# A change to a kernel

A Trainium2 kernel in Tile. Each change is traced through the code before it is run; then its result is given, and at the end why.

## The inputs

From the reference program:

~~~python
kernel_name = 'mk_recurrent_d2_jaxref_r8_923da4'
~~~

The reference program's inputs, by name, type and shape:

~~~text
L0_attn_x: float32 [16, 256, 128]
L0_attn_conv_w: float32 [128, 1, 4]
L0_attn_conv_b: float32 [128]
L0_attn_W_r: float32 [128, 128]
L0_attn_b_r: float32 [128]
L0_attn_W_i: float32 [128, 128]
L0_attn_b_i: float32 [128]
L0_attn_log_a: float32 [128]
L0_attn_W_out: float32 [128, 128]
L0_attn_gamma: float32 [128]
L0_ffn_ln1_g: float32 [128]
L0_ffn_ln1_b: float32 [128]
L0_ffn_w_qkv: float32 [128, 384]
L0_ffn_b_qkv: float32 [384]
L0_ffn_w_o: float32 [128, 128]
L0_ffn_b_o: float32 [128]
L0_ffn_ln2_g: float32 [128]
L0_ffn_ln2_b: float32 [128]
L0_ffn_gate_w: float32 [128, 8]
L0_ffn_gate_b: float32 [8]
L0_ffn_W1: float32 [8, 128, 512]
L0_ffn_b1: float32 [8, 512]
L0_ffn_W2: float32 [8, 512, 128]
L0_ffn_b2: float32 [8, 128]
L1_attn_qkv_w: float32 [384, 128]
L1_attn_q_norm_w: float32 [8]
L1_attn_q_norm_b: float32 [8]
L1_attn_k_norm_w: float32 [8]
L1_attn_k_norm_b: float32 [8]
L1_attn_proj_w: float32 [128, 128]
L1_attn_proj_b: float32 [128]
L1_ffn_w_gate: float32 [352, 128]
L1_ffn_w_up: float32 [352, 128]
L1_ffn_w_down: float32 [128, 352]
~~~

## The kernel

This version passes the check below. Parts that the changes do not touch are left out, as marked.

~~~python
from contextlib import ExitStack
import numpy as np
import concourse.bass as bass
import concourse.tile as tile
from concourse import mybir
from concourse._compat import with_exitstack
from concourse.masks import make_identity, make_upper_triangular
F32 = mybir.dt.float32
F32R = mybir.dt.float32r
U32 = mybir.dt.uint32
I32 = mybir.dt.int32
AF = mybir.ActivationFunctionType
# ... lines 13 to 16 left out
P = 128
D = 128
B = 16
L = 256
NTOK = B * L
TB = 512
SEQS = [1, 1] + [2] * 6 + [1, 1]
# ... lines 24 to 29 left out
E = 8
DFF = 512
NFC = DFF // P
GTILES = [2 * n // P + E - 1 for n in GTOK]
MAXT = max(GTILES)
NXN, NX2, NX1, NON, NVX = 4, 2, 2, 3, 4
# ... lines 36 to 41 left out
V_QNW, V_QNB, V_KNW, V_KNB, V_BV = 14, 15, 16, 17, 18
V_B1 = 19
NV = V_B1 + E * NFC
R_GAMMA, R_BO, R_PB, R_GB, R_IOTA = 0, 128, 256, 384, 392
NR = 400
# ... lines 47 to 52 stand in the diff
    tc: tile.TileContext,
    x: bass.AP,
    vecs: bass.AP,
    rows: bass.AP,
    wmat: bass.AP,
    w1: bass.AP,
    w2: bass.AP,
    b2: bass.AP,
    wgu: bass.AP,
# ... lines 62 to 68 stand in the diff
    p3 = ctx.enter_context(tc.tile_pool(name="p3", bufs=3))
    sm = ctx.enter_context(tc.tile_pool(name="sm", bufs=3))
    dram = ctx.enter_context(tc.tile_pool(name="dram", bufs=1, space=bass.MemoryType.DRAM))
    psum = ctx.enter_context(tc.tile_pool(name="psum", bufs=8, space=bass.MemoryType.PSUM))
# ... lines 73 to 79 stand in the diff
        return ap.rearrange("p (t d) -> p t d", d=D)
    def tok(name, tag, nt, bufs=1):
        return tiles(buf(name, tag, nt * D, bufs))
    def tmp(name, n=TB, dtype=F32):
        return buf(name, "tmp", n, 11, dtype)
    def ttok(name, nt):
        return tiles(tmp(name, nt * D))
    def load_x(i, name):
        nt, _, tb = dims(i)
# ... lines 89 to 124 left out
    def bc(ap, k):
        return ap.unsqueeze(2).to_broadcast([ap.shape[0], ap.shape[1], k])
    def bt(ap, k):
        return ap.unsqueeze(1).to_broadcast([ap.shape[0], k, ap.shape[1]])
# ... lines 129 to 135 left out
    def inv_sqrt(dst, src, mul, eps):
        nc.gpsimd.tensor_scalar(dst, src, mul, eps, ALU.mult, ALU.add)
        nc.gpsimd.tensor_tensor(dst, dst, neghalf.to_broadcast(list(dst.shape)), ALU.pow)
    def normalize(dst, src, eps, name):
        nt = src.shape[1]
        st = sm.tile([P, nt, 6], F32, tag="st", name=f"st_{name}")
        mv = sm.tile([P, nt, 2], F32, tag="mv", name=f"mv_{name}")
        rstd = sm.tile([P, nt], F32, tag="rstd", name=f"rstd_{name}")
        for t in range(nt):
            nc.vector.bn_stats(st[:, t, :], src[:, t, :])
# ... lines 146 to 157 stand in the diff
        for t in range(nt):
            nc.tensor.transpose(pt[:, t * P : (t + 1) * P], src[:, t, :], ident)
        return pt
    def fp4(src, n, name, parts=P, twice=False):
# ... lines 162 to 168 left out
        pin(nc.vector.tensor_reduce(am, blocks(src), AX.X, ALU.max, apply_absolute_value=True))
        nc.vector.tensor_scalar(am, am, 1.0 / 6.0, 2e-12 if twice else 1e-12, ALU.mult, ALU.max)
        nc.vector.tensor_scalar(rs, am, 1.0 + 2.0**-22, None, ALU.mult)
        nc.vector.reciprocal(rs, rs)
# ... lines 173 to 185 stand in the diff
    b2hi = sm.tile([16, D], F32R, tag="b2hi", name="b2hi", bufs=1)
    b2p = cp.tile([16, D], F32R, name="b2p")
    def load_experts():
# ... lines 189 to 198 stand in the diff
    z = v(V_LOGA)
    nc.scalar.activation(la[:, 0:1], z, AF.Abs)
    nc.scalar.activation(la[:, 0:1], la[:, 0:1], AF.Exp, scale=-1.0)
    nc.vector.tensor_scalar(la[:, 1:2], la[:, 0:1], 1.0, None, ALU.add)
    nc.vector.tensor_scalar(la[:, 2:3], la[:, 1:2], 1.0, None, ALU.subtract)
    nc.vector.tensor_sub(la[:, 2:3], la[:, 0:1], la[:, 2:3])
    nc.vector.reciprocal(la[:, 3:4], la[:, 1:2])
    nc.vector.tensor_mul(la[:, 2:3], la[:, 2:3], la[:, 3:4])
    nc.scalar.activation(la[:, 4:5], la[:, 1:2], AF.Ln)
# ... lines 208 to 222 left out
    nc.vector.tensor_copy(bvb, v(V_BV).to_broadcast([P, D]))
    pbo = bank("pbo")
# ... lines 225 to 234 left out
    raw_gu = p1.tile([P, 2, 4, D], F32, tag="qk", name="raw_gu")[:88]
    def load_gate():
        for a in range(2):
            wq = yield from fp4(raw_gu[:, a].rearrange("p n k -> p (n k)"), 4 * D, f"wgu{a}", parts=88)
            pt = bank(f"ptw{a}")
# ... lines 240 to 244 left out
        raw_d = p1.tile([P, I1], F32, tag="qk", name="raw_d")
        nc.gpsimd.dma_start(out=raw_d, in_=wdn)
        wq = yield from fp4(raw_d, I1, "wdn")
        pt = bank("ptwd")
# ... lines 249 to 251 left out
    vxs = [cp.tile([P, TB // P, H * 24], F32, name=f"vx{k}") for k in range(NVX)]
# ... lines 253 to 256 left out
    qds = [dram.tile([4, P, TB], F32, name=f"qd{k}") for k in range(4)]
    kds = [dram.tile([4, P, TB], F32, name=f"kd{k}") for k in range(4)]
    def fill_operands(ds):
# ... lines 260 to 262 left out
        for d in ds:
            for src in (zero, one)[: 1 + (any(d is k for k in kds))]:
                pin(
                    nc.sync.dma_start(
                        out=d.rearrange("j (g r) t -> r (j g) t", g=4)[KS : KS + src.shape[0]],
# ... lines 268 to 274 left out
    def fill_slots():
        zero = tmp("zeros")
        nc.gpsimd.memset(zero, 0.0)
        for k in range(2):
            n = GTOK[k] * E * D // P
            have = 0
            for end in (n, E * max(GTOK[k::2]) * D // P):
                if end > have:
                    dst = hsl[k][have * P // D : end * P // D].rearrange("(p n) d -> p (n d)", p=P)
# ... lines 284 to 298 stand in the diff
        nt, ns, tb = dims(i)
        xn = xns[i]
        pt = transposed(xn, f"x{i}")
        ptv = pt.rearrange("p (s l) -> p s l", s=ns)
        xT = tmp(f"xT{i}", tb)
        xTv = xT.rearrange("p (s l) -> p s l", s=ns)
        nc.scalar.copy(xT, pt)
# ... lines 306 to 317 stand in the diff
            nc.tensor.matmul(pg, wm[:, w0 : w0 + P], xc, start=True, stop=True)
            gt = tmp(f"gate_{nm}{i}", tb)
            nc.scalar.activation(gt, pg, AF.Tanh, bias=sv[:, k : k + 1], scale=0.5)
# ... lines 321 to 340 stand in the diff
                po[:, t, :], hs[:, t * P : (t + 1) * P], wm[:, W_OUT : W_OUT + P], start=True, stop=True
            )
        sq = ttok(f"sq{i}", nt)
        ms = sm.tile([P, 4], F32, tag="ms", name=f"ms{i}")[:, :nt]
# ... lines 345 to 351 stand in the diff
                s0[:, t, :],
                po[:, t, :],
                ms[:, t : t + 1],
                row[:, R_GAMMA : R_GAMMA + D],
                ALU.mult,
# ... lines 357 to 363 stand in the diff
        for nm, (hi, lo), d, order in (
            ("Q", parts[0], qds[2 * lay + i % 2], (0, 0, 1)),
            ("K", parts[1], kds[2 * lay + i % 2], (0, 1, 0)),
        ):
# ... lines 368 to 385 stand in the diff
        yield from normalize(hp, xn, 1e-5, f"b{i}")
# ... lines 387 to 393 stand in the diff
            nc.tensor.matmul(
                pq, wm[:, W_QKV + k * P : W_QKV + (k + 1) * P], hT, start=True, stop=True
            )
            hi = tmp(f"{nm}hi{i}", tb, F32R)
            lo = tmp(f"{nm}lo{i}", tb, F32R)
# ... lines 399 to 407 stand in the diff
                pv[:, t, :],
                hT[:, t * P : (t + 1) * P],
                wm[:, W_QKV + 2 * P : W_QKV + 3 * P],
                start=True,
                stop=True,
            )
        nc.scalar.copy(
# ... lines 415 to 423 stand in the diff
        for jp in range(2):
            for qc in range(2):
                for g in range(4):
                    r = 32 * g
                    ps = bank(f"ps{nm_}{qc}{jp}{g}").rearrange("p (j k) -> p j k", j=2)
                    for jj in range(2):
                        j = 2 * jp + jj
                        nc.tensor.matmul(
                            ps[:, jj, :],
                            QA[r : r + KS, j, qc * P : (qc + 1) * P],
                            KA[r : r + KS, j, :],
                            start=True,
                            stop=True,
                        )
                    h = 8 * jp + g
# ... lines 439 to 453 stand in the diff
        nmT = sm.tile([2 * H, L], F32R, tag="nmT", name=f"nmT{nm_}", bufs=2)
        nc.scalar.copy(nmT, pn.bitcast(F32))
        nd = dram.tile([2, 4, 4, L], F32, tag="nd", name=f"nd{nm_}", bufs=3)
# ... lines 457 to 466 stand in the diff
        if s == 0:
            ons[lay, i] = tok(f"on{lay}_{i}", "on", dims(i)[0], NON)
        po = bank(f"po{nm_}").rearrange("p (b q) -> p b q", b=2)
        ee = {}
        def weights(h):
            j, r = h // 4, 32 * (h % 4)
            ps = bank(f"pst{nm_}{h}").rearrange("p (c q) -> p c q", c=2)
# ... lines 474 to 481 left out
            ee[h] = p1.tile([P, 2, L], F32, tag="ee", name=f"ee{nm_}{h}", bufs=6)
            nc.scalar.activation(ee[h], ps, AF.Exp)
        def sums(b, jj, kc):
            for gg in range(4):
                h = 8 * b + 2 * gg + jj
                c = 48 * (h // 2) + 16 * jj
                nc.tensor.matmul(
                    po[32 * gg : 32 * gg + 32, b, :],
                    vx[:, 2 * s + kc, c : c + 32],
                    ee[h][:, kc, :],
                    start=(jj == 0 and kc == 0),
                    stop=(jj == 1 and kc == 1),
                )
        for b in range(2):
# ... lines 496 to 511 stand in the diff
                nc.tensor.transpose(pq[:, c, b, :], oTs[:, b, c * P : (c + 1) * P], ident)
        pqv = pq.rearrange("p c b (h m) -> p (c b h) m", m=16)
        rd = sm.tile([P, 2 * H], F32, tag="rd", name=f"rd{nm_}", bufs=2)
        nc.vector.reciprocal(rd, pqv[:, :, DK])
        nc.vector.tensor_tensor(
            ons[lay, i][:, 2 * s : 2 * s + 2, :].rearrange("p t (h d) -> p (t h) d", d=DK),
            pqv[:, :, :DK],
# ... lines 519 to 533 stand in the diff
            nc.tensor.matmul(
                po[:, t, :], oT[:, t * P : (t + 1) * P], wm[:, w0 : w0 + P], start=True, stop=True
            )
        return po
    def finish_0(i):
        nt, ns, tb = dims(i)
        x2 = x2s[i] = tok(f"x2{i}", "x2", nt, NX2)
        padd(x2, xns[i], bt(bo, nt))
# ... lines 542 to 555 stand in the diff
        padd(g1, g1, x1s.pop(i))
        nc.sync.dma_start(
            out=out[o : o + tb, :].rearrange("(t p) d -> p t d", p=P), in_=g1
        )
        tell("out", i)
    def prepare_2(i):
        nt, ns, tb = dims(i)
        g = GROUP[i]
        x2 = x2s.pop(i)
        hp = ttok(f"h2p{i}", nt)
        yield from normalize(hp, x2, 1e-5, f"c{i}")
# ... lines 567 to 573 stand in the diff
                pl[:, t, :], h2T[:, t * P : (t + 1) * P], wm[:, W_GATE : W_GATE + E], start=True, stop=True
# ... lines 575 to 581 stand in the diff
            nc.vector.max(m8[:, t, :], lg[:, t, :])
            nc.vector.max_index(i8[:, t, :], m8[:, t, :], lg[:, t, :])
        top = sm.tile([P, 2, 4], F32, tag="top", name=f"top{i}")[:, :, :nt]
        nc.vector.tensor_copy(top.rearrange("p k t -> p t k"), i8[:, :, 0:2])
# ... lines 586 to 595 left out
        else:
            nc.vector.tensor_copy(sofar[:, 0], counts.pop(g).bitcast(F32))
        for t in range(nt):
            nc.vector.tensor_tensor(
# ... lines 600 to 606 stand in the diff
        nc.tensor.matmul(pe[:, nt], onesr, sofar[:, nt], start=True, stop=True)
        at = sm.tile([P, 5, E], F32, tag="at", name=f"at{i}")[:, : nt + 1]
        nc.vector.tensor_tensor(at[:, :nt], pe[:, :nt], bt(room(g), nt), ALU.add)
        nc.vector.tensor_copy(at[:, nt], pe[:, nt])
        pk = sm.tile([P, 2, 4, E], F32, tag="pk", name=f"pk{i}")[:, :, :nt]
        for k in range(2):
            nc.vector.tensor_tensor(pk[:, k], oh[:, k], at[:, :nt], ALU.mult)
# ... lines 614 to 617 left out
        for t in range(nt):
            for k in range(2):
                put = nc.gpsimd.indirect_dma_start(
                    out=hsl[g % 2][: E * GTOK[g]],
                    out_offset=bass.IndirectOffsetOnAxis(ap=slot[:, k, t : t + 1], axis=0),
                    in_=hp[:, t, :],
                    in_offset=None,
                )
# ... lines 626 to 638 stand in the diff
        routes[i] = oh, pos, gw
        if i == GROUPS[g][-1]:
            assign(g, at[:, nt])
    rooms, jobs, puts = {}, {}, {}
    def room(g):
        n = GTOK[g]
        if n not in rooms:
            rooms[n] = cp.tile([P, E], F32, name=f"room{n}")
            nc.vector.tensor_scalar(rooms[n], row[:, R_IOTA : R_IOTA + E], float(n), None, ALU.mult)
        return rooms[n]
    def assign(g, cnt):
# ... lines 650 to 657 left out
        nc.vector.tensor_scalar(left, tiles_, -float(P), float(GTOK[g]), ALU.mult, ALU.add)
        shift = sm.tile([P, E], F32, tag="shift", name=f"shift{g}", bufs=2)
        nc.vector.scalar_tensor_tensor(shift, base, float(P), room(g), ALU.mult, ALU.subtract)
# ... lines 661 to 667 left out
        nc.vector.scalar_tensor_tensor(rw, num[:, 1 : 1 + n], float(P), rw, ALU.mult, ALU.add)
        at = sm.tile([P, 3, MAXT + 1], I32, tag="job", name=f"job{g}", bufs=2)[:, :, :n]
        nc.vector.tensor_scalar(at[:, 0], rw, float(E * GTOK[g] - P), None, ALU.min)
        nc.vector.tensor_scalar(at[:, 1], ex, float(P), None, ALU.mult)
        nc.vector.tensor_scalar(at[:, 2], ex, float(DFF), None, ALU.mult)
        oh16 = sm.tile([16, MAXT], F32R, tag="oh16", name=f"oh16{g}", bufs=2)[:, :n]
        nc.vector.tensor_scalar(oh16, ex[:16], low[:, 0:1], None, ALU.is_equal)
# ... lines 675 to 678 left out
        for j in range(0, n, 16):
            m = min(16, n - j)
            pr = tmp(f"pr{g}_{j}", m * NFC * E).rearrange("p (j c e) -> p j c e", c=NFC, e=E)
            pmul(
                pr,
                ohe[:, j : j + m].unsqueeze(2).to_broadcast([P, m, NFC, E]),
                b1v.unsqueeze(1).to_broadcast([P, m, NFC, E]),
# ... lines 686 to 692 stand in the diff
            ap, engines=(engine,), min_val=0, max_val=top, skip_runtime_bounds_check_because=clamped
        )[1]
    def experts(g):
        n = GTILES[g]
        job, oh16, bias, _ = jobs[g]
        w1f = w1.rearrange("e p f -> (e p) f")
        w2f = w2s.rearrange("p e c d -> p (e c d)")
        raws, hTs, w1s, hids, offs, wregs = {}, {}, {}, {}, {}, {}
        def load_rows(c):
# ... lines 702 to 704 left out
            raws[c] = hr = tiles(buf(f"hr{g}_{c}", "hr", m * P, 2))
            for q in range(m):
                get = nc.sync.dma_start(out=hr[:, q, :], in_=hsl[g % 2][bass.ds(rr[q], P), :])
                for put in puts[g]:
                    tc.add_manual_dep(get.ins, put, SYNC)
        def load_w1(j):
            w1s[j] = buf(f"w1t{g}_{j}", "w1t", DFF, W1BUFS)
            nc.sync.dma_start(out=w1s[j], in_=w1f[bass.ds(wregs[j // 4][j % 4], P), :])
        def split_rows(c):
            hr = raws.pop(c)
            m = hr.shape[1] * P
            pt = transposed(hr, f"hs{g}_{c}")
            hTs[c] = hT = buf(f"hsT{g}_{c}", "hsT", m, 2)
            nc.scalar.activation(hT, pt, AF.Identity, bias=v(V_LN2B), scale=v(V_LN2G))
            offs[c] = regs(job[0:1, 2, 4 * c : 4 * c + m // P], ENG.PE, (E - 1) * DFF)
# ... lines 720 to 733 stand in the diff
                wt = w1s.pop(j)
                hids[j] = p1.tile([P, NFC, P], F32, tag="hid", name=f"hid{g}_{j}", bufs=3)
                for fc in range(NFC):
                    nc.tensor.matmul(
                        ph[:, fc, :],
                        wt[:, fc * P : (fc + 1) * P],
                        hTs[c][:, q * P : (q + 1) * P],
                        start=True,
                        stop=True,
                    )
                for fc in range(NFC):
# ... lines 745 to 765 stand in the diff
                    po[:, q % 2, :],
                    hid[:, fc, :],
                    w2f[:, bass.ds(offs[c][q] + fc * D, D)],
                    start=False,
# ... lines 770 to 785 stand in the diff
        oh, pos, gw = routes.pop(i)
        shift = jobs[g][3]
        pk = sm.tile([P, 2 * 4, E], F32, tag="pk", name=f"pk2{i}")[:, : 2 * nt]
        for k in range(2):
# ... lines 790 to 800 left out
                    in_=osl[g % 2][: P * GTILES[g]],
                    in_offset=bass.IndirectOffsetOnAxis(ap=row_[:, k, t : t + 1], axis=0),
                )
        xb = load_x(i, "xr")
# ... lines 805 to 811 stand in the diff
            for t in range(nt):
# ... lines 813 to 826 stand in the diff
        xn1 = xn1s[i] = tok(f"xn1{i}", "xn1", nt)
        yield from normalize(xn1, x1, 1e-5, f"d{i}")
        tell("xn1", i)
# ... lines 830 to 837 stand in the diff
        for t in range(nt):
            pq = bank(f"pqkv{i}_{t}")[:, : 3 * D]
            nc.tensor.matmul(
                pq, xnT[:, t * P : (t + 1) * P], wm[:, W_QKV1 : W_QKV1 + 3 * D], start=True, stop=True
            )
            nc.scalar.copy(qk[:, t, :], pq[:, : 2 * D])
            nc.scalar.activation(sqs[t // 2][:, t % 2], pq[:, : 2 * D], AF.Square)
            nc.scalar.copy(
# ... lines 846 to 856 stand in the diff
                sq.rearrange("p t (h d) -> p (t h) d", d=DK),
                AX.X,
# ... lines 859 to 877 stand in the diff
        nc.vector.tensor_reduce(km, kf.rearrange("p (s l) -> p s l", s=ns), AX.X, ALU.add)
        nc.vector.tensor_scalar(km, km, 1.0 / L, None, ALU.mult)
        for s in range(ns):
            sl = slice(s * L, (s + 1) * L)
# ... lines 882 to 885 left out
    def feed_forward(i):
        nt, ns, tb = dims(i)
        xn1 = xn1s.pop(i)
        xq = yield from fp4(xn1.rearrange("p t d -> p (t d)"), tb, f"x{i}")
        tell("xq", i)
# ... lines 891 to 897 stand in the diff
            hh = p1.tile([P, 2, I1], F32, tag="hh", name=f"hh{i}_{t2}")
            for tt in range(2):
                t = 2 * t2 + tt
                pu = [bank(f"pu{i}_{t}{a}")[:, :I1] for a in range(2)]
                for a in range(2):
                    nc.tensor.matmul(
                        pu[a],
                        xqT[:, t * P : (t + 1) * P],
                        wguT[:, a * I1 : (a + 1) * I1],
                        start=True,
# ... lines 908 to 917 stand in the diff
                pt = bank(f"pth{i}_{t}")[:, : 3 * P].rearrange("p (c q) -> p c q", c=3)
                hqT = p1.tile([P, 3, P], F32, tag="hqT", name=f"hqT{i}_{t}", bufs=2)
                for c, (k0, kn) in enumerate(CH):
# ... lines 921 to 975 stand in the diff
        (lay, i) for n in range(NBLK + AHEAD) for lay, i in ((0, n), (1, n - AHEAD)) if 0 <= i < NBLK
    ]
    units = [(lay, i, s) for lay, i in order for s in range(SEQS[i])]
    spawn(chain(*(largest(*u) for u in units)))
# ... lines 980 to 995 stand in the diff
    def loaded(lay, i):
        return [("ops", lay, i, SEQS[i] - 1)] if 0 <= i < NBLK else []
    for i in range(NBLK):
        seqs = range(SEQS[i])
        g = GROUP[i]
        spawn(
            prepare_0(i),
            prio=2,
            keys=after("s0", i - NXN) + loaded(0, i - 2) + ([("qk", 0, i - 1)] if i else []),
        )
        spawn(recurrence(i), prio=1, keys=after("s0", i - 1) + [("ops", 0, i, 0)])
        spawn(
            prepare_2(i),
            prio=2,
            keys=after("h2", i - 1) + ([("moe", g - 2)] if g > 1 else []) + [("x2", i), ("fill", g % 2)],
        )
        spawn(finish_0(i), prio=2, keys=after("h2", i - NX2) + [("on", 0, i, s) for s in seqs])
        spawn(add_gate(i), prio=1, keys=after("out", i - NX1) + after("x1", i - 1) + [("moe", g), ("s0", i)])
        spawn(prepare_1(i), prio=2, keys=after("xq", i - 1) + loaded(1, i - 2) + [("x1", i)])
        spawn(
            feed_forward(i), prio=2, keys=after("g1", i - 1) + [("xn1", i), ("qk", 1, i), ("gate",)]
        )
        spawn(finish_1(i), prio=2, keys=[("g1", i)] + [("on", 1, i, s) for s in seqs])
    fill_operands(qds[:1] + kds[:1])
    spawn(load_rest(), keys=[("ops", 0, 0, 0)])
# ... lines 1021 to 1027 stand in the diff
    n = {k: np.asarray(a) for k, a in inputs.items()}
    l0 = {k[8:]: a for k, a in n.items() if k.startswith("L0_attn_")}
    f0 = {k[7:]: a for k, a in n.items() if k.startswith("L0_ffn_")}
    l1 = {k[8:]: a for k, a in n.items() if k.startswith("L1_attn_")}
    f1 = {k[7:]: a for k, a in n.items() if k.startswith("L1_ffn_")}
    shape = l0["x"].shape
    def col(a):
        return a.reshape(-1, 1)
    vecs = np.concatenate(
        [
# ... lines 1038 to 1048 left out
            col(np.tile(l1["q_norm_w"], H)),
            col(np.tile(l1["q_norm_b"], H)),
            col(np.tile(l1["k_norm_w"], H)),
            col(np.tile(l1["k_norm_b"], H)),
# ... lines 1053 to 1057 left out
    rows = np.concatenate(
        [l0["gamma"], f0["b_o"], l1["proj_b"], f0["gate_b"], np.arange(E, dtype=np.float32)]
    )
    wmat = np.concatenate(
# ... lines 1062 to 1073 left out
    arrays = {
# ... lines 1075 to 1081 left out
        "wgu": np.concatenate([f1["w_gate"], f1["w_up"]], axis=0),
        "wdn": f1["w_down"],
    }
    arrays = {f"in_{k}": np.ascontiguousarray(a) for k, a in arrays.items()}
    nc = bacc.Bacc("TRN2", target_bir_lowering=False, num_devices=1)
    args = [nc.dram_tensor(k, a.shape, F32, kind="ExternalInput").ap() for k, a in arrays.items()]
    args.append(nc.dram_tensor("out_x", (NTOK, D), F32, kind="ExternalOutput").ap())
    with tile.TileContext(nc) as tc:
        recurrent_block_kernel(tc, *args)
    r = run_bass_kernel_spmd(nc, [arrays], core_ids=[0])
    return r.results[0]["out_x"].reshape(shape)
~~~

## The check

Each version is built for the chip and then run in the instruction-level simulator with its race detector on. The run must end, and the outputs must be finite and agree with the reference within bounds. A version can fail by a data race, a semaphore race, a deadlock, NaN or inf, wrong values, a read of memory that it has not written, or a refusal by the build. The simulator fills memory that was never written with NaN and refuses most reads of bytes that still belong to an earlier tile. Tile gives a tile its slot at its first write; tiles of one tag take their slots in the order in which the code first writes them, while other ready work may be reordered; a deadlock over slots is found when the kernel is built.

## Change 1, to the kernel above

~~~diff
--- before.py
+++ after.py
@@ -47,6 +47,126 @@
 W_R, W_I, W_OUT, W_QKV, W_O, W_QKV1, W_P1, W_GATE = 0, 128, 256, 384, 768, 896, 1280, 1408
 NW = 1416
 KS, KST = 24, 26
+class Model:
+    ENGINES = ("tensor", "vector", "scalar", "gpsimd", "sync")
+    def __init__(self, nc):
+        self.nc = nc
+        self.free = dict.fromkeys(self.ENGINES, 0.0)
+        self.ready = {}
+        self.banks = [0.0] * 8
+        self.bank = {}
+        self.table = None
+        self.done = {}
+        self.tasks = []
+        self.now = self.last = 0.0
+    def __getattr__(self, name):
+        if name not in self.ENGINES:
+            return getattr(self.nc, name)
+        model, eng = self, getattr(self.nc, name)
+        class Engine:
+            def __getattr__(self, op):
+                f = getattr(eng, op)
+                def call(*args, **kwargs):
+                    model.account(name, op, args, kwargs)
+                    return f(*args, **kwargs)
+                return call if callable(f) else f
+        return Engine()
+    @staticmethod
+    def place(ap):
+        return getattr(getattr(ap, "tensor", ap), "name", None)
+    def take_bank(self, ap):
+        at = min(self.banks)
+        k = self.bank[self.place(ap)] = self.banks.index(at)
+        self.ready[self.place(ap)] = (at, "bank")
+        self.banks[k] = float("inf")
+        return ap
+    def account(self, name, op, args, kwargs):
+        aps = [a for a in (*args, *kwargs.values()) if hasattr(a, "shape")]
+        if not aps:
+            return
+        out = [a for a in (kwargs.get("out", aps[0]), kwargs.get("accum_out")) if a is not None]
+        n = max([float(np.prod(a.shape[1:])) for a in aps if len(a.shape) > 1] or [1.0])
+        start = max(self.free[name], self.now)
+        for a in aps:
+            at, by = self.ready.get(self.place(a), (0.0, name))
+            start = max(start, at + (0.06 if by != name else 0.0))
+        by, late = name, 0.0
+        if "dma" in op:
+            by, late = "dma", 2.0 + float(np.prod(aps[0].shape)) * 4 / 300e3
+            took = 0.05 if name == "scalar" else 0.5
+            if name == "gpsimd":
+                took = 1.04
+        elif name == "tensor":
+            n = float(np.prod(out[0].shape[1:]))
+            wide = op == "matmul" and args[1].dtype == F32
+            took = n * 4.18e-4 * (4 if wide else 2)
+            if op == "matmul" and not wide and n == 512:
+                took /= 2
+            if op == "matmul" and args[1].shape[-1] == 32:
+                took *= 0.28
+            if op == "matmul" and args[1].shape[0] < 32:
+                took *= 0.5
+        elif name == "vector":
+            took = 0.07 + n * (6.25e-3 if op == "reciprocal" else 1.04e-3)
+            if op in ("tensor_copy", "tensor_scalar"):
+                took = 0.07 + n * 0.53e-3
+        elif name == "scalar":
+            took = 0.06 + n * 0.82e-3
+            if op == "activation":
+                took += 0.09
+                table = {AF.Exp: 0, AF.Tanh: 0, AF.Sqrt: 1, AF.Ln: 2}.get(args[2])
+                if table is not None and table != self.table:
+                    took, self.table = took + 1.3, table
+        else:
+            took = 0.1 + n * 2.2e-3
+            if args and args[-1] == ALU.pow:
+                took = 0.3 + n * 0.165
+        end = self.free[name] = start + took
+        for a in out:
+            self.ready[self.place(a)] = (end + late, by)
+        self.last = max(self.last, end + late)
+        if name != "tensor":
+            for a in aps:
+                if self.place(a) in self.bank:
+                    self.banks[self.bank[self.place(a)]] = end
+    def tell(self, *key):
+        self.done[key] = self.last
+    def at(self, w):
+        if isinstance(w, tuple):
+            return self.done.get(w)
+        if w == "bank":
+            return min(self.banks)
+        if isinstance(w, str):
+            return self.free[w] - LEAD
+        if isinstance(w, float):
+            return w
+        return self.ready.get(self.place(w), (0.0,))[0]
+    def spawn(self, gen, keys=(), prio=0, then=None):
+        self.tasks.append([gen, list(keys), prio, then])
+    def run(self):
+        while self.tasks:
+            best = None
+            self.now = max(self.now, self.free["tensor"])
+            for t in self.tasks:
+                at = [self.at(w) for w in t[1]]
+                if None in at:
+                    continue
+                at = max(at, default=0.0)
+                key = (max(at, self.now), -t[2], at)
+                if best is None or key < best[0]:
+                    best = (key, t)
+            assert best is not None, [t[1] for t in self.tasks]
+            self.now = best[0][0]
+            t = best[1]
+            self.last = self.now
+            try:
+                wait = next(t[0])
+                t[1] = [self.last] if wait is None else wait
+            except StopIteration:
+                self.tasks.remove(t)
+                if t[3]:
+                    self.tell(*t[3])
+LEAD = 1.2
 @with_exitstack
 def recurrent_block_kernel(
     ctx: ExitStack,
@@ -62,7 +182,7 @@
     wdn: bass.AP,
     out: bass.AP,
 ):
-    nc = tc.nc
+    model = nc = Model(tc.nc)
     cp = ctx.enter_context(tc.tile_pool(name="cp", bufs=1))
     p1 = ctx.enter_context(tc.tile_pool(name="p1", bufs=1))
     p2 = ctx.enter_context(tc.tile_pool(name="p2", bufs=2))
@@ -73,7 +193,7 @@
     def dims(i):
         return SEQS[i] * L // P, SEQS[i], SEQS[i] * L
     def bank(name, n=TB):
-        return psum.tile([P, TB], F32, tag="bank", name=name)[:, :n]
+        return model.take_bank(psum.tile([P, TB], F32, tag="bank", name=name))[:, :n]
     def buf(name, tag, n, bufs=1, dtype=F32):
         return p1.tile([P, TB], dtype, tag=tag, name=name, bufs=bufs)[:, :n]
     def tiles(ap):
@@ -146,12 +266,12 @@
         for t in range(nt):
             nc.vector.bn_aggr(mv[:, t, :], st[:, t, :])
         inv_sqrt(rstd, mv[:, :, 1], 1.0, eps)
-        yield 0.0, 3.8
+        yield
         for t in range(nt):
             nc.vector.tensor_scalar(
                 dst[:, t, :], src[:, t, :], mv[:, t, 0:1], rstd[:, t : t + 1], ALU.subtract, ALU.mult
             )
-        yield 0.0, 1.8
+        yield
     def transposed(src, name):
         nt = src.shape[1]
         pt = bank(f"pt_{name}", nt * P)
@@ -173,13 +293,13 @@
         if twice:
             nc.vector.tensor_scalar(am, am, 0.5, None, ALU.mult)
         pmul(blocks(y), blocks(src), bc(rs, 16))
-        yield 0.0, 2.0 + n / 300
+        yield
         nc.vector.tensor_scalar(g.bitcast(U32), y.bitcast(U32), EXPO, None, ALU.bitwise_and)
         nc.vector.tensor_scalar(g, g, 1.0, 1.5 * 2.0**22, ALU.max, ALU.mult)
         padd(y, y, g)
         psub(y, y, g)
         pmul(blocks(y), blocks(y), bc(am, 16))
-        yield 0.0, 1.5 + n / 120
+        yield
         return y
     w2s = cp.tile([P, E, NFC, D], F32, name="w2s")
     b2raw = sm.tile([16, D], F32, tag="b2raw", name="b2raw", bufs=1)
@@ -189,10 +309,10 @@
         for e in range(0, E, 4):
             src = w2[e : e + 4].rearrange("e (c p) d -> p e c d", p=P)
             pin(nc.sync.dma_start(out=w2s[:, e : e + 4], in_=src))
-            yield 0.0, 0.0
+            yield
         for k in range(2):
             pin(nc.sync.dma_start(out=b2raw[E * k : E * k + E], in_=b2))
-        yield 0.0, 4.0
+        yield
         pin(nc.vector.tensor_copy(b2hi, b2raw))
         nc.vector.scalar_tensor_tensor(b2p, b2hi.bitcast(F32), low[:, 1:2], b2raw, ALU.mult, ALU.add)
     la = cp.tile([P, 6], F32, name="la")
@@ -284,15 +404,13 @@
                     m = (end - have) // TB
                     nc.gpsimd.dma_start(out=dst.rearrange("p (m c) -> p m c", m=m), in_=bt(zero, m))
                     have = end
-                    yield 0.0, 0.0
+                    yield
     def load_rest():
         yield from load_experts()
         fill_operands(qds[1:] + kds[1:])
+        tell("filled")
         pin(nc.sync.dma_start(out=raw_gu, in_=wgu.rearrange("(a n p) k -> p a n k", p=88, a=2)))
-    done = {}
-    clock = [0.0]
-    def tell(*key, after=0.0):
-        done[key] = clock[0] + after
+    tell, spawn = model.tell, model.spawn
     xns, s0s, x2s, x1s, xn1s, s1s, g1s = {}, {}, {}, {}, {}, {}, {}
     ops, ons, routes, counts = {}, {}, {}, {}
     def recurrence(i):
@@ -306,12 +424,12 @@
         xc = tmp(f"xc{i}", tb)
         xcv = xc.rearrange("p (s l) -> p s l", s=ns)
         nc.scalar.activation(xcv, ptv, AF.Identity, bias=v(V_CONVB), scale=v(V_CONVW + 3))
-        yield 0.45, 2.0
+        yield
         for j in range(1, 4):
             nc.vector.scalar_tensor_tensor(
                 xcv[:, :, j:], xTv[:, :, : L - j], v(V_CONVW + 3 - j), xcv[:, :, j:], ALU.mult, ALU.add
             )
-        yield 0.0, 2.5
+        yield
         gates = []
         for k, (w0, nm) in enumerate(((W_R, "r"), (W_I, "i"))):
             pg = bank(f"pg{nm}{i}", tb)
@@ -321,20 +439,20 @@
             gates.append(gt)
         a, inp = gates
         nc.scalar.activation(a, a, AF.Exp, bias=c4, scale=c4)
-        yield 1.8, 4.5
+        yield
         nc.vector.scalar_tensor_tensor(inp, inp, 1.0, xc, ALU.add, ALU.mult)
         bs = tmp(f"bs{i}", tb)
         nc.vector.scalar_tensor_tensor(bs, a, -1.0, a, ALU.mult, ALU.mult)
         nc.vector.tensor_scalar(bs, bs, 1.0, 0.0, ALU.add, ALU.max)
-        yield 0.0, 2.5
+        yield
         nc.scalar.activation(bs, bs, AF.Sqrt, scale=0.25)
         pmul(bs, bs, inp)
-        yield 0.0, 4.0
+        yield
         hs = tmp(f"hs{i}", tb)
         for s in range(ns):
             sl = slice(s * L, (s + 1) * L)
             nc.vector.tensor_tensor_scan(hs[:, sl], a[:, sl], bs[:, sl], 0.0, ALU.mult, ALU.add)
-        yield 0.0, 1.5
+        yield
         po = bank(f"pout{i}", tb).rearrange("p (t d) -> p t d", t=nt)
         for t in range(nt):
             nc.tensor.matmul(
@@ -345,7 +463,7 @@
         for t in range(nt):
             nc.scalar.activation(sq[:, t, :], po[:, t, :], AF.Square, accum_out=ms[:, t : t + 1])
         inv_sqrt(ms, ms, 1.0 / D, 1e-6)
-        yield 0.9, 4.5
+        yield
         s0 = ttok(f"s0{i}", nt)
         for t in range(nt):
             nc.vector.scalar_tensor_tensor(
@@ -357,7 +475,7 @@
                 ALU.mult,
             )
         nc.sync.dma_start(out=s0d[i].rearrange("(t p) d -> p t d", p=P), in_=s0)
-        tell("s0", i, after=3.0)
+        tell("s0", i)
     def gather(key, parts):
         lay, i = key
         nt, ns, tb = dims(i)
@@ -368,18 +486,18 @@
             dv = d.rearrange("j (g r) t -> (j g) r t", g=4)
             for t, o in enumerate(order):
                 nc.sync.dma_start(out=dv[:, 8 * t : 8 * t + 8, :tb], in_=(hi, lo)[o].bitcast(F32))
-        tell("qk", lay, i, after=8.0)
+        tell("qk", lay, i)
     def load_operands(lay, i, s):
         for nm, ds in (("Q", qds), ("K", kds)):
             A = p1.tile([P, 4, L], F32R, tag=f"{nm}A", name=f"{nm}A{lay}_{i}_{s}", bufs=3)
             d = ds[2 * lay + i % 2][:, :, s * L : (s + 1) * L]
             nc.sync.dma_start(out=A.bitcast(F32), in_=d.rearrange("j r t -> r j t"))
             ops.setdefault((lay, i, s), []).append(A)
-        tell("ops", lay, i, s, after=6.0)
+        tell("ops", lay, i, s)
     def prepare_0(i):
         nt, ns, tb = dims(i)
         xb = load_x(i, "xa") if i else xb0
-        yield 0.0, 4.0
+        yield
         xn = xns[i] = tok(f"xn{i}", "xn", nt, NXN)
         yield from normalize(xn, xb, 1e-5, f"a{i}")
         hp = ttok(f"hp{i}", nt)
@@ -387,7 +505,7 @@
         pt = transposed(hp, f"h{i}")
         hT = tmp(f"hT{i}", tb)
         nc.scalar.activation(hT, pt, AF.Identity, bias=v(V_LN1B), scale=v(V_LN1G))
-        yield 0.45, 2.0
+        yield
         parts = []
         for k, (nm, b) in enumerate((("q", sv[:, 2:3]), ("k", v(V_BK)))):
             pq = bank(f"p{nm}{i}", tb)
@@ -399,9 +517,9 @@
             nc.scalar.activation(hi, pq, AF.Identity, bias=b)
             nc.vector.scalar_tensor_tensor(lo, pq, b, hi.bitcast(F32), ALU.add, ALU.subtract)
             parts.append((hi, lo))
-            yield 0.9, 1.0
+            yield
         gather((0, i), parts)
-        yield ("v", order.index((0, i)) - NVX)
+        yield [("v", order.index((0, i)) - NVX)]
         pv = bank(f"pv{i}", tb).rearrange("p (t d) -> p t d", t=nt)
         for t in range(nt):
             nc.tensor.matmul(
@@ -415,9 +533,9 @@
             vxs[order.index((0, i)) % NVX][:, :nt].rearrange("p t (n a c) -> p (t n) a c", a=3, c=16)[:, :, 0::2, :DK],
             pv.rearrange("p t (n a d) -> p (t n) a d", a=2, d=DK),
         )
-        yield 0.9, 1.0
+        yield
     def largest(lay, i, s):
-        yield ("ops", lay, i, s)
+        yield [("ops", lay, i, s)]
         nm_ = f"{lay}_{i}_{s}"
         QA, KA = ops[lay, i, s]
         nm = sm.tile([P, 2, H], F32, tag="nm", name=f"nm{nm_}", bufs=2)
@@ -439,15 +557,15 @@
                     nc.vector.tensor_reduce(
                         nm[:, qc, h : h + 5 : 4], ps, AX.X, ALU.max, negate=True
                     )
-                    yield 0.23, S_PACE
-        spawn(hand_over(lay, i, s, nm), prio=2)
+                    yield ["vector", "bank"]
+        spawn(hand_over(lay, i, s, nm), prio=2, keys=[nm])
     def hand_over(lay, i, s, nm):
         nm_ = f"{lay}_{i}_{s}"
         QA = ops[lay, i, s][0]
         nms = sm.tile([P, 2, 2, H], F32R, tag="nms", name=f"nms{nm_}", bufs=2)
         nc.vector.tensor_copy(nms[:, :, 0], nm)
         nc.vector.tensor_tensor(nms[:, :, 1], nm, nms[:, :, 0].bitcast(F32), ALU.subtract)
-        yield 0.0, 1.0
+        yield
         pn = bank(f"pn{nm_}").bitcast(F32R)[: 2 * H, :L]
         for qc in range(2):
             nc.tensor.transpose(pn[:, qc * P : (qc + 1) * P], nms[:, qc], identr)
@@ -457,10 +575,10 @@
         nc.sync.dma_start(out=nd.rearrange("a j g t -> (a j g) t"), in_=nmT.bitcast(F32))
         for a in range(2):
             nc.sync.dma_start(out=QA.bitcast(F32)[KS + a : P : 32], in_=nd[a].rearrange("j g t -> g j t"))
-        tell("m", lay, i, s, after=7.0)
-        yield 0.2, 0.0
+        tell("m", lay, i, s)
+        yield
     def weigh(lay, i, s):
-        yield ("m", lay, i, s)
+        yield [("m", lay, i, s)]
         nm_ = f"{lay}_{i}_{s}"
         QA, KA = ops[lay, i, s]
         vx = vxs[order.index((lay, i)) % NVX]
@@ -496,16 +614,17 @@
             for jj in range(2):
                 for gg in range(4):
                     weights(8 * b + 2 * gg + jj)
-                    yield 0.23, W_PACE
+                    yield ["scalar", "bank"]
                 for kc in range(2):
+                    yield [ee[h] for h in ee]
                     sums(b, jj, kc)
-                    yield 0.5, 0.5
+                yield ["bank"]
         tell("w", lay, i, s)
         if s == SEQS[i] - 1:
             tell("v", order.index((lay, i)))
         oTs = p1.tile([P, 2, L], F32, tag="oTs", name=f"oTs{nm_}")
         nc.scalar.copy(oTs, po)
-        yield 0.0, 1.3
+        yield
         pq = bank(f"pqn{nm_}").rearrange("p (c b m) -> p c b m", c=2, b=2)
         for c in range(2):
             for b in range(2):
@@ -519,15 +638,15 @@
             bc(rd, DK),
             ALU.mult,
         )
-        tell("on", lay, i, s, after=2.0)
-        yield 0.45, 0.0
+        tell("on", lay, i, s)
+        yield
     def project(lay, i):
         nt, ns, tb = dims(i)
         on = ons.pop((lay, i))
         pt = transposed(on, f"o{lay}_{i}")
         oT = tmp(f"oT{lay}_{i}", tb)
         nc.scalar.copy(oT, pt)
-        yield 0.45, 1.7
+        yield
         po = bank(f"pwo{lay}_{i}", tb).rearrange("p (t d) -> p t d", t=nt)
         w0 = (W_O, W_P1)[lay]
         for t in range(nt):
@@ -542,14 +661,14 @@
         po = yield from project(0, i)
         nc.vector.tensor_tensor(x2, po, x2, ALU.add)
         nc.sync.dma_start(out=x2d[i].rearrange("(t p) d -> p t d", p=P), in_=x2)
-        tell("x2", i, after=2.0)
-        yield 0.9, 0.0
+        tell("x2", i)
+        yield
     def finish_1(i):
         nt, ns, tb = dims(i)
         s1 = ttok(f"s1{i}", nt)
         po = yield from project(1, i)
         nc.vector.tensor_tensor(s1, po, bt(row[:, R_PB : R_PB + D], nt), ALU.add)
-        yield 0.9, 0.0
+        yield
         g1 = g1s.pop(i)
         pmul(g1, g1, s1)
         o = sum(SEQS[:i]) * L
@@ -567,7 +686,7 @@
         pt = transposed(hp, f"h2{i}")
         h2T = tmp(f"h2T{i}", tb)
         nc.scalar.activation(h2T, pt, AF.Identity, bias=v(V_LN2B), scale=v(V_LN2G))
-        yield 0.45, 1.8
+        yield
         pl = bank(f"pl{i}", tb)[:, : nt * E].rearrange("p (t e) -> p t e", t=nt)
         for t in range(nt):
             nc.tensor.matmul(
@@ -575,7 +694,7 @@
             )
         lg = sm.tile([P, 4, E], F32, tag="lg", name=f"lg{i}")[:, :nt]
         nc.vector.tensor_tensor(lg, pl, bt(row[:, R_GB : R_GB + E], nt), ALU.add)
-        yield 0.4, 1.0
+        yield
         m8 = sm.tile([P, 4, 8], F32, tag="m8", name=f"m8{i}")[:, :nt]
         i8 = sm.tile([P, 4, 8], U32, tag="i8", name=f"i8{i}")[:, :nt]
         for t in range(nt):
@@ -600,7 +719,7 @@
                 sofar[:, t + 1], sofar[:, t].bitcast(F32), mine[:, t].bitcast(F32), ALU.add
             )
         counts[g] = sofar[:, nt]
-        yield 0.0, 4.0
+        yield
         pe = bank(f"pe{i}")[:, : (nt + 1) * E].rearrange("p (t e) -> p t e", t=nt + 1)
         nc.tensor.matmul(pe[:, :nt], trir, mine, start=True, stop=False)
         nc.tensor.matmul(pe[:, :nt], onesr, sofar[:, :nt], start=False, stop=True)
@@ -626,13 +745,13 @@
                 tc.declare_no_dep(put.ins, group=f"puts{g}", reason="rows of their own")
                 tc.add_to_no_dep_group(f"puts{g}", put.ins)
                 puts.setdefault(g, []).append(put.ins.name)
-        tell("h2", i, after=3.0 + 2.1 * nt)
-        yield 0.2, 1.5
+        tell("h2", i)
+        yield
         gw = sm.tile([P, 2, 4], F32, tag="gw", name=f"gw{i}", bufs=NBLK)[:, :, :nt]
         e2 = sm.tile([P, 4], F32, tag="e2", name=f"e2{i}")[:, :nt]
         nc.vector.tensor_tensor(e2, m8[:, :, 1], m8[:, :, 0], ALU.subtract)
         nc.scalar.activation(e2, e2, AF.Exp)
-        yield 0.0, 1.0
+        yield
         nc.vector.tensor_scalar(gw[:, 1, :], e2, 1.0, None, ALU.add)
         nc.vector.reciprocal(gw[:, 0, :], gw[:, 1, :])
         nc.vector.tensor_tensor(gw[:, 1, :], gw[:, 0, :], e2, ALU.mult)
@@ -686,7 +805,7 @@
             )
             nc.vector.tensor_reduce(bias[:, j : j + m], pr, AX.X, ALU.add)
         jobs[g] = at, oh16, bias, shift
-        tell("grp", g, after=5.0)
+        tell("grp", g)
     clamped = "computed on the chip from counts that cannot exceed the rooms"
     def regs(ap, engine, top):
         return nc.values_load_multi_w_load_instructions(
@@ -720,14 +839,14 @@
         load_rows(0)
         for j in range(min(n, 2)):
             load_w1(j)
-        yield 0.0, 3.5
+        yield [raws[0]]
         split_rows(0)
         if n > 4:
             load_rows(1)
-        yield 0.45, 2.5
         for j in range(n + LAG):
+            c, q = j // 4, j % 4
             if j < n:
-                c, q = j // 4, j % 4
+                yield [hTs[c], w1s[j], "scalar", "bank"]
                 if j + 2 < n:
                     load_w1(j + 2)
                 ph = bank(f"ph{g}_{j}").rearrange("p (c s) -> p c s", c=NFC)
@@ -745,21 +864,22 @@
                     nc.scalar.activation(
                         hids[j][:, fc, :], ph[:, fc, :], AF.Relu, bias=bias[:, j, fc : fc + 1]
                     )
-                yield 0.85, 0.85
                 if q == 1 and 4 * c + 4 < n:
+                    yield [raws[c + 1], "bank"]
                     split_rows(c + 1)
-                    yield 0.45, 0.45
                 if q == 2 and 4 * c + 8 < n:
                     load_rows(c + 2)
-            jj = j - LAG
-            if jj < 0:
+            j -= LAG
+            if j < 0:
                 continue
-            c, q = jj // 4, jj % 4
+            c, q = j // 4, j % 4
+            m = min(4, n - 4 * c)
+            hid = hids.pop(j)
+            yield [hid, "bank"]
             if q % 2 == 0:
-                po = bank(f"pm{g}_{jj}")[:, : 2 * D].rearrange("p (t d) -> p t d", t=2)
-            hid = hids.pop(jj)
+                po = bank(f"pm{g}_{j}")[:, : 2 * D].rearrange("p (t d) -> p t d", t=2)
             nc.tensor.matmul(
-                po[:, q % 2, :], oh16[:, jj : jj + 1].to_broadcast([16, P]), b2p, start=True, stop=False
+                po[:, q % 2, :], oh16[:, j : j + 1].to_broadcast([16, P]), b2p, start=True, stop=False
             )
             for fc in range(NFC):
                 nc.tensor.matmul(
@@ -770,16 +890,14 @@
                     stop=(fc == NFC - 1),
                 )
             if q == 0:
-                m = min(4, n - jj)
                 ost = tiles(buf(f"ost{g}_{c}", "ost", m * P, 2))
-            if q % 2 or jj == n - 1:
+            if q % 2 or j == n - 1:
                 k = q % 2 + 1
                 nc.scalar.copy(ost[:, q + 1 - k : q + 1], po[:, :k])
             if q == m - 1:
                 dst = osl[g % 2][4 * c * P : (4 * c + m) * P]
                 nc.scalar.dma_start(out=dst.rearrange("(q p) d -> p q d", p=P), in_=ost)
-            yield 0.9, 0.9
-        tell("moe", g, after=4.0)
+        tell("moe", g)
     def add_gate(i):
         nt, ns, tb = dims(i)
         g = GROUP[i]
@@ -805,7 +923,7 @@
         x2, s0 = ttok(f"x2r{i}", nt), ttok(f"s0r{i}", nt)
         nc.sync.dma_start(out=x2, in_=x2d[i].rearrange("(t p) d -> p t d", p=P))
         nc.sync.dma_start(out=s0, in_=s0d[i].rearrange("(t p) d -> p t d", p=P))
-        yield 0.0, 3.0 + 2.1 * nt
+        yield
         g0 = ttok(f"g0{i}", nt)
         th = ttok(f"th{i}", nt)
         for k, src in enumerate((x2, g0)):
@@ -813,14 +931,14 @@
                 nc.vector.scalar_tensor_tensor(
                     g0[:, t, :], oo[:, k, t, :], gw[:, k, t : t + 1], src[:, t, :], ALU.mult, ALU.add
                 )
-        yield 0.0, 1.5
+        yield
         nc.scalar.activation(th, g0, AF.Tanh, scale=0.5)
-        yield 0.0, 1.2
+        yield
         nc.vector.scalar_tensor_tensor(g0, th, 1.0, g0, ALU.add, ALU.mult)
         nc.vector.tensor_tensor(g0, g0, s0, ALU.mult)
         x1 = x1s[i] = tok(f"x1{i}", "x1", nt, NX1)
         nc.vector.tensor_tensor(x1, g0, xb, ALU.add)
-        tell("x1", i, after=2.0)
+        tell("x1", i)
     def prepare_1(i):
         nt, ns, tb = dims(i)
         x1 = x1s[i]
@@ -830,8 +948,8 @@
         pt = transposed(xn1, f"y{i}")
         xnT = tmp(f"xnT{i}", tb)
         nc.scalar.copy(xnT, pt)
-        yield 0.45, 1.8
-        yield ("v", order.index((1, i)) - NVX)
+        yield
+        yield [("v", order.index((1, i)) - NVX)]
         qk = p1.tile([P, 4, 2 * D], F32, tag="qk", name=f"qk{i}")[:, :nt]
         vx = vxs[order.index((1, i)) % NVX].rearrange("p t (n c) -> p t n c", c=48)
         sqs = [tmp(f"sqk{i}{t2}").rearrange("p (t c) -> p t c", t=2) for t2 in range(nt // 2)]
@@ -846,11 +964,11 @@
                 vx[:, t].rearrange("p n (a c) -> p n a c", a=3)[:, :, 0::2, :DK],
                 pq[:, 2 * D :].rearrange("p (n a d) -> p n a d", a=2, d=DK),
             )
-            yield 0.66, 0.66
+            yield
         nh = nt * 2 * H
         qkh = qk.rearrange("p t (h d) -> p (t h) d", d=DK)
         va = sm.tile([P, 8 * H], F32, tag="va", name=f"va{i}", bufs=1)[:, :nh]
-        yield 0.0, 1.0
+        yield
         for t2, sq in enumerate(sqs):
             nc.vector.tensor_reduce(
                 va[:, t2 * 4 * H : (t2 + 1) * 4 * H],
@@ -859,19 +977,19 @@
                 ALU.add,
             )
         nc.vector.tensor_scalar(va, va, 1.0 / DK, 1e-5, ALU.mult, ALU.add)
-        yield 0.0, 2.0
+        yield
         nc.scalar.activation(va, va, AF.Sqrt)
-        yield 0.0, 2.5
+        yield
         nc.vector.reciprocal(va, va)
         nc.vector.tensor_tensor(qkh, qkh, bc(va, DK), ALU.mult)
-        yield 0.0, 2.8
+        yield
         qf, kf = tmp(f"qf{i}", tb), tmp(f"kf{i}", tb)
         tl = {nm: tmp(f"{nm}1{i}", tb, F32R) for nm in ("qhi", "qlo", "khi", "klo")}
         pt = transposed(qk[:, :, :D], f"q{i}")
         nc.scalar.activation(qf, pt, AF.Identity, bias=sv[:, 4:5], scale=sv[:, 3:4])
         pt = transposed(qk[:, :, D:], f"k{i}")
         nc.scalar.activation(kf, pt, AF.Identity, bias=v(V_KNB), scale=v(V_KNW))
-        yield 0.9, 2.5
+        yield
         nc.vector.tensor_copy(tl["qhi"], qf)
         nc.vector.tensor_tensor(tl["qlo"], qf, tl["qhi"].bitcast(F32), ALU.subtract)
         km = sm.tile([P, 2], F32, tag="km", name=f"km{i}")[:, :ns]
@@ -891,7 +1009,7 @@
         pt = transposed(xq.rearrange("p (t d) -> p t d", t=nt), f"xq{i}")
         xqT = tmp(f"xqT{i}", tb)
         nc.scalar.copy(xqT, pt)
-        yield 0.45, 1.8
+        yield
         g1 = g1s[i] = tok(f"g1{i}", "g1", nt)
         pd = bank(f"pd{i}", tb).rearrange("p (t d) -> p t d", t=nt)
         for t2 in range(nt // 2):
@@ -908,10 +1026,10 @@
                         stop=True,
                     )
                 nc.scalar.activation(hh[:, tt, :], pu[0], AF.Tanh, scale=0.5)
-                yield 1.2, 1.5
+                yield
                 nc.vector.scalar_tensor_tensor(hh[:, tt, :], hh[:, tt, :], 1.0, pu[0], ALU.add, ALU.mult)
                 nc.vector.tensor_tensor(hh[:, tt, :], hh[:, tt, :], pu[1], ALU.mult)
-                yield 0.0, 1.0
+                yield
             hq = yield from fp4(hh.rearrange("p t f -> p (t f)"), 2 * I1, f"h{i}_{t2}", twice=True)
             for tt in range(2):
                 t = 2 * t2 + tt
@@ -921,55 +1039,25 @@
                     nc.tensor.transpose(pt[:kn, c, :], hq[:, tt * I1 + k0 : tt * I1 + k0 + kn], ident)
                 nc.scalar.copy(hqT[:, 0:2, :], pt[:, 0:2, :])
                 nc.scalar.copy(hqT[: CH[2][1], 2, :], pt[: CH[2][1], 2, :])
-                yield 0.35, 1.6
+                yield
                 for c, (k0, kn) in enumerate(CH):
                     nc.tensor.matmul(
                         pd[:, t, :], hqT[:kn, c, :], wdT[:kn, c, :], start=(c == 0), stop=(c == 2)
                     )
-                yield 0.66, 0.0
+                yield
         if i:
-            yield ("out", i - 1)
+            yield [("out", i - 1)]
         th = ttok(f"th1{i}", nt)
         nc.scalar.activation(th, pd, AF.Tanh, scale=0.5)
-        yield 0.0, 1.2
+        yield
         nc.vector.scalar_tensor_tensor(g1, th, 1.0, pd, ALU.add, ALU.mult)
-        tell("g1", i, after=1.0)
+        tell("g1", i)
     LAG, OOBUFS, W1BUFS = 2, 1, 4
     onesf = cp.tile([P, E], F32, name="onesf")
     nc.gpsimd.memset(onesf, 1.0)
-    tasks = []
-    def spawn(gen, prio=0, after=0.0, keys=(), then=None):
-        tasks.append([prio, clock[0] + after, gen, list(keys), then])
-    def run():
-        while tasks:
-            best = None
-            for t in tasks:
-                if any(k not in done for k in t[3]):
-                    continue
-                ready = max([t[1]] + [done[k] for k in t[3]])
-                key = (max(ready, clock[0]), -t[0], ready)
-                if best is None or key < best[0]:
-                    best = (key, t)
-            assert best is not None, [t[3] for t in tasks]
-            t = best[1]
-            clock[0] = best[0][0]
-            t[3] = []
-            try:
-                part = next(t[2])
-            except StopIteration:
-                tasks.remove(t)
-                if t[4]:
-                    tell(*t[4])
-                continue
-            if isinstance(part[0], str):
-                t[1], t[3] = clock[0], [part]
-            else:
-                t[1] = clock[0] + part[1]
-                clock[0] += part[0]
     def chain(*gens):
         for g in gens:
             yield from g
-    S_PACE, W_PACE = 0.65, 0.55
     for k in range(NVX):
         tell("v", -1 - k)
     order = [
@@ -980,16 +1068,16 @@
     spawn(chain(*(weigh(*u) for u in units)), prio=1)
     def expert_lane():
         for g in range(len(GROUPS)):
-            yield ("grp", g)
+            yield [("grp", g)]
             yield from experts(g)
     spawn(expert_lane(), prio=-1)
     def load_lane():
         for n, u in enumerate(units):
-            yield ("qk", *u[:2])
+            yield [("qk", *u[:2])] + ([("filled",)] if n else [])
             if n >= 3:
-                yield ("w", *units[n - 3])
+                yield [("w", *units[n - 3])]
             load_operands(*u)
-            yield 0.0, 0.0
+            yield
     spawn(load_lane(), prio=2)
     def after(what, i, *more):
         return [(what, i, *more)] if 0 <= i < NBLK else []
@@ -1021,7 +1109,7 @@
     spawn(chain(fill_slots()), keys=[("ops", 0, 0, 0)], then=("fill", 0))
     spawn(chain(), keys=[("fill", 0)], then=("fill", 1))
     spawn(load_gate(), keys=[("x2", 0)], then=("gate",))
-    run()
+    model.run()
 def kernel(**inputs):
     import concourse.bacc as bacc
     from concourse.bass_utils import run_bass_kernel_spmd
~~~

### Trace

1. Hunks in order.
- H1 adds class `Model`: a wrapper over `nc` with modelled engine clocks, 8 modelled banks, a `done` table and a task runner; `LEAD = 1.2`.
- H2 `model = nc = Model(tc.nc)`; H3 `bank` passes its tile through `take_bank`.
- H4-H5 (`normalize`, `fp4`) replace `yield a, b` with `yield`; H6-H7 do so for `load_experts` and `fill_slots`, drop `done`/`clock`, and add `tell("filled")`.
- `recurrence`, `gather`, `load_operands`, `prepare_0/1/2`, `project`, `finish_0/1`, `add_gate`, `feed_forward`: bare yields, key lists, no `after=`.
- `largest`: yields `["vector", "bank"]`; `hand_over` spawned with `keys=[nm]`. `weigh`: waits on `ee`, and one yield after each kc pair.
- `experts`: yields name tiles; the tail uses `j -= LAG`; `m` is computed each trip.
- The old `run` is removed; `load_lane` gains `("filled",)`; `model.run()`.
No shape, pool size, tag or operand of an instruction changes. What changes is emission order.

2. Does the wrapper forward calls unchanged? `call` runs `model.account(...)`, then `return f(*args, **kwargs)`, so `put.ins`, `get.ins` and `pin(...)` still receive the instruction. `nc.values_load_multi_w_load_instructions` is not in `ENGINES`, so it goes to `getattr(self.nc, name)`. Forwarding is intact.

3. Can `account` raise? Matmul uses `args[1].dtype`, and every printed matmul passes three positional operands. `table` uses `args[2]`, and every printed activation passes the function third. DMAs use keywords with `out` first, so `aps[0]` is the destination. `accum_out` is an AP and is filtered for None. `args[-1] == ALU.pow` meets an enum or a number in printed gpsimd calls. Setup calls on left-out lines are not visible.

4. Runner: are key kinds handled? `at` takes a tuple as a told key, then "bank", then an engine string, then a float, else a tile. `_yield_` None gives `[self.last]`, a float, since `now = last = 0.0` and `took` are floats. `keys=[nm]` becomes a list holding a tile and lands in `ready.get(...)`. Old spawns use only keywords `prio`, `keys`, `then`, all present in the new signature. The spawn inside `largest` appends during `next`, after the scan of tasks has ended. No type fault.

5. Can the modelled banks become infinite and stall? `take_bank` sets `inf`, and a non-tensor access resets it. If all eight were inf, `at` is inf, which still compares and is not None; `inf - LEAD` is inf, no NaN. Emission continues in priority order. A modelled shortage alone cannot trip `assert best is not None`.

6. Real PSUM: eight slots. Tiles held across a yield: `po` in `weigh` (1), `pout` in `recurrence` (1), `pd` (1), `pu` pair (2), `pm` of experts over an even/odd pair (1). Each of those generators has one instance active at a time: `weigh` and `experts` are chains, `recurrence(i)` waits `s0 i-1`, `feed_forward(i)` waits `g1 i-1`. Sum 6. The rest (`pt`, `pg`, `ps`, `pq`, `pv`, `pl`, `pe`, `pn`, `pwo`, `ph` and others like them) are read before the next yield; `finish_0` reads `po` right after `project` returns. Two slots stay for short tiles, so bank allocation advances.

7. Experts by hand, n > 4. `load_rows(0)`, `load_w1(0)`, `load_w1(1)`, `yield [raws[0]]`, `split_rows(0)`, `load_rows(1)`.
- j=0: `yield [hTs[0], w1s[0], ...]`: both exist; then `load_w1(2)`. Tail j=-2: continue.
- j=1: q=1, `raws[1]` exists, `split_rows(1)` makes `hTs[1]`.
- j=2: q=2, `load_rows(2)` if n > 8. Tail j=0: `hids.pop(0)`, m = min(4, n), `po` made, `ost` made.
- j=4: `hTs[1]` exists from j=1; `w1s[4]` from j=2.
- j=n, n+1: the head is skipped, and the tail uses the recomputed c, q. The last copy is under `j == n - 1`, the DMA under `q == m - 1`.
`j -= LAG` does not disturb the range loop. Hids: j, j-1, j-2 live, three slots in `bufs=3`. hr and hsT have at most two live each. Indices agree with the old code.

8. `weigh`: four `ee` per jj, then `yield [ee[h] for h in ee]` before `sums`. On kc=0 all four are written. For jj=1 four more are made after the sums of jj=0 are emitted, so six slots are enough. The start/stop flags and order of sums in `po` are unchanged, hence accumulation is as before.

9. Is an operand load emitted before the fill of its rows? Unit 0 is (0,0,0) and reads `qds[0]`, `kds[0]`, filled by the direct `fill_operands(qds[:1] + kds[:1])`. Every n >= 1 now waits `("filled",)`, told after `fill_operands(qds[1:] + kds[1:])`. Cycle? `load_rest` waits `("ops",0,0,0)`, told by unit 0 without the new key. It closes, and without a key cycle.

10. `raw_gu` is written at the end of `load_rest` and read in `load_gate`, keyed only on `("x2", 0)`. Block 0 has one sequence, so x2(0) does not pass through "filled". Which comes first? `load_rest` has two w2 DMAs of 262144 elements, each 2 + 3.5 us in the model, then short ones: about 15 us after ops(0,0,0). x2(0) needs 16 `largest` steps at roughly 0.6 us of vector (about 10), a hand-over with chained DMAs (several us), 16 exp steps of about 0.57 us (9), then `project`. That is near 30 us, so the read follows the write, by time and not by key.

11. Reuse of DRAM across groups. `qds` rewriting: `gather(i)` stays behind `loaded(.., i - 2)`. `hsl[g % 2]`: `prepare_2` waits `("moe", g - 2)`. `osl[g % 2]`: `experts(g)` waits only `("grp", g)`, while `add_gate` of group g-2 reads it. grp(g) needs weigh(0, last), which the unit chain places behind weigh(1, last - AHEAD - 1), which needs that x1. Coverage of group g-2 depends on GROUPS and AHEAD, on left-out lines; the chain order is the same as before. Priority 1 against -1 helps too.

12. Tag "tmp", 11 slots, is the remaining suspicion. Peaks: `prepare_0` 5 (hT and four parts), `recurrence` about 4, `prepare_1` about 6, `add_gate` about 5, `feed_forward` 1. The sum exceeds 11, so a hold-and-wait is conceivable; nothing in `Model` counts tmp slots. The peaks are short, though: `prepare_0` and `prepare_1` hold their parts only up to `gather`, and both are gated by loads of block i-2. Tile may run other ready work, so a full tag alone does not block. A cycle over "tmp" needs every holder to be stuck behind a wait for another tmp, directly or through another tag such as "bank". The printed lines show neither a forced cycle nor a bound.

13. Slots of x2, x1, xn1, s0 and g1 keep their keys (`h2`, `out`, `xq`, `g1`). QA/KA have `bufs=3` behind `("w", units[n-3])`. `vxs` stays behind `("v", ...)`. Semaphores are generated by Tile from the new order, so an altered interleave is synchronised anew.

14. Weighing: no certain fault found. The foremost possible fault is a slot deadlock over "tmp", then a stale `osl`. The riskiest new access is the earlier operand load against the fills, closed by `([("filled",)] if n else [])`. The forecast is a pass, with deadlock as the main alternative.

Verdict before the run: it passes the check (chance of passing: 67 in 100).

### Result

The version passed the check.

## Why change 1 passed

A near version produced NaN or inf:

~~~text
NonfiniteError: qd1_164 has 32768 nan elements, 25%
~~~

From that version to this one:

~~~diff
--- before.py
+++ after.py
@@ -409,4 +409,5 @@
         yield from load_experts()
         fill_operands(qds[1:] + kds[1:])
+        tell("filled")
         pin(nc.sync.dma_start(out=raw_gu, in_=wgu.rearrange("(a n p) k -> p a n k", p=88, a=2)))
     tell, spawn = model.tell, model.spawn
@@ -1073,5 +1074,5 @@
     def load_lane():
         for n, u in enumerate(units):
-            yield [("qk", *u[:2])]
+            yield [("qk", *u[:2])] + ([("filled",)] if n else [])
             if n >= 3:
                 yield [("w", *units[n - 3])]
~~~

The place most easily broken is the operand load against the fill of its extra rows. `gather` writes rows 0 to 23 of each 32-row group of `qds` and `kds`; `fill_operands` writes the group's last 8 rows from `KS`. `load_operands` reads all 32. Tile orders a read behind a write only if the write comes earlier in the code's order, and `Model.run` now sets that order from modelled time. The key `("qk", *u[:2])` covers only the rows from `gather`. The passing version adds `([("filled",)] if n else [])`, and `tell("filled")` stands after `fill_operands(qds[1:] + kds[1:])`. Unit 0 needs no key, because `fill_operands(qds[:1] + kds[:1])` is emitted before the run.

The near version lacks those two lines and reports `qd1_164 has 32768 nan elements, 25%`. One load reads 4 x 128 x 256 = 131072 elements; 8 of every 32 rows is 25 %, or 32768. `qd1` is layer 0 with an odd block, likely block 1, whose load was emitted before the fill. The earlier passing kernel had no such key either; its written delays, such as `after=8.0` on "qk" against 4.0 in `load_experts`, kept the fill first. The deciding rule comes from the code and from the message's count.

On a chip. No chip run of this version is shown, and a pass in the simulator leaves that open.

The trace in hindsight. The forecast was right. Step 9 decided it: the new key puts every later load behind the fill and closes no cycle, since `load_rest` waits only for unit 0.

Step 13 is false in "Slots of x2, x1, xn1, s0 and g1 keep their keys": `s0 = ttok(...)` has no tag of its own but takes a "tmp" slot, and key "s0" at `i - NXN` guards the xn slots.

Step 10 rests on modelled times, step 11 on `GROUPS` and `AHEAD`, which are left out, and step 12 on estimated peaks. The pass settles all three for this emission order: no slot deadlock over "tmp", no stale `osl`, and no early read of `raw_gu`. It gives no key that would protect them in another order.

To carry over. When a change lets a timing model choose the order in which instructions are emitted, check for each DRAM buffer that every writer of every row read, constant fill rows included, is tied to the reader by a key or by fixed code order (as the fill for unit 0, emitted before the run), and not by written delays.
